# A change to a kernel

A Trainium2 kernel in raw Bass. Each change is traced through the code before it is run; then its result is given, and at the end why.

## The inputs

The reference program's inputs, by name, type and shape:

~~~text
L0_attn_x: float32 [8, 512, 256]
L0_attn_Wq: float32 [256, 256]
L0_attn_bq: float32 [256]
L0_attn_Wk: float32 [256, 256]
L0_attn_bk: float32 [256]
L0_attn_Wv: float32 [256, 256]
L0_attn_bv: float32 [256]
L0_attn_Wo: float32 [256, 256]
L0_attn_bo: float32 [256]
L0_ffn_w_gate: int32 [768, 256]
L0_ffn_w_up: int32 [768, 256]
L0_ffn_w_down: int32 [256, 768]
L1_attn_Wq: float32 [1024, 256]
L1_attn_Wk: float32 [1024, 256]
L1_attn_Wv: float32 [1024, 256]
L1_attn_Wo: float32 [256, 1024]
L1_ffn_W_r: float32 [256, 256]
L1_ffn_W_k: float32 [256, 256]
L1_ffn_W_v: float32 [256, 256]
L1_ffn_mu_r: float32 [256]
L1_ffn_mu_k: float32 [256]
~~~

## The kernel

This version passes the check below. Parts that the changes do not touch are left out, as marked.

~~~python
import numpy as np
import concourse.bass as bass
from concourse import mybir
from contextlib import ExitStack
F32 = mybir.dt.float32
F32R = mybir.dt.float32r
I32 = mybir.dt.int32
BF16 = mybir.dt.bfloat16
ALU = mybir.AluOpType
ACT = mybir.ActivationFunctionType
BATCH, T, D = 8, 512, 256
P = 128
NT = T // P
NC = D // P
EPS = 1e-5
BANK = 512
H0, HD0 = 16, 16
ROW0 = 64
KMAX = 3 * HD0
HID = 768
NM = HID // P
WSCALE = 1.0 / 127.0
H1, HD1 = 16, 64
F1 = H1 * HD1
NP1 = H1 // 2
CLAMP = 50.0
PAIRS = 8
PSLOTS = 3
UNITS = 5
MASKED = -1.0e30
class Signal:
    def __init__(self, sem, per, before=0):
        self.sem, self.per, self.before = sem, per, before
    def at(self, i, n):
        return i * self.per + n + self.before
class Ring:
    def __init__(self, banks, full, free, before=0):
        self.banks, self.full, self.free = banks, full, free
        full.before, free.before = before, before + len(banks)
    def bank(self, n):
        return self.banks[n % len(self.banks)]
    def claim(self, i, n):
        return self.free.at(i, n - len(self.banks) + 1)
    def arrived(self, i, n):
        return self.full.at(i, n + 1)
def unit_cols(e, kt):
    if kt == 0:
        return 2 * e, 0, 512
    if kt == 1:
        return 2 * e + 1, 0, 384
# ... lines 51 to 56 stand in the diff
    return {name: n for n, name in enumerate(names)}
def hold(nc, holder, ones):
    nc.gpsimd.tensor_tensor(holder, ones[:, 0:1], ones[:, 1:2], ALU.mult)
def mask_pair(pool, nc, probs, done):
    for part in (probs[:, :, 0:P], probs[:, 1:4:2, 384:512], probs[:, 4:5, 256:384]):
# ... lines 62 to 67 stand in the diff
    with ExitStack() as ctx:
        psum = ctx.enter_context(nc.psum_tensor("psum", [P, 8, BANK], F32))
        banks = [psum[:, b, :] for b in range(8)]
        ident = ctx.enter_context(nc.sbuf_tensor("ident", [P, P], F32))
        expo = ctx.enter_context(nc.sbuf_tensor("expo", [P, NT], F32))
        block = ctx.enter_context(nc.Block())
# ... lines 74 to 80 stand in the diff
        self.loaded = [sem(f"w_loaded{n}") for n in range(self.slots)]
        self.high_done, self.low_done = sem("w_hi"), sem("w_lo")
    def raw(self, n):
        src, _, _, integer = self.plan[n]
        dst = self.staging[n % self.slots][:, :src.shape[1]]
        return dst.bitcast(I32) if integer else dst
# ... lines 87 to 90 left out
    def high(self, act, n):
        act.wait_ge(self.loaded[n % self.slots], 16 * (n // self.slots + 1))
        self.nc.scalar.activation(self.plan[n][1], self.raw(n), ACT.Copy).then_inc(self.high_done, 1)
    def low(self, dve, n):
        dve.wait_ge(self.high_done, n + 1)
        self.nc.vector.tensor_tensor(self.plan[n][2], self.raw(n), self.plan[n][1].bitcast(F32),
                                     ALU.subtract).then_inc(self.low_done, 1)
class Norm:
    def __init__(self, nc, sb, sig, expo, name, count):
        self.nc, self.expo = nc, expo
# ... lines 101 to 109 left out
    def statistics(self, dve, i, n, src, eps):
# ... lines 111 to 118 left out
        nc.vector.tensor_scalar(self.veps[:], self.mv[:, :, 1], eps, None,
                                ALU.add).then_inc(self.var_ready.sem, 1)
# ... lines 121 to 130 left out
        last = nc.tensor.matmul(out, l(c), r(c), start=(k == 0), stop=(k == len(todo) - 1))
    return last
def token_major(nc, out, x, w, t, cols, chunks):
    return product(nc, out, [(lambda c, p=p: p[:, c, t * P:(t + 1) * P], lambda c, q=q: q[:, c, cols])
                             for p, q in split_terms(*x, *w)], chunks)
def width_major(nc, out, x, w, cols, chunks):
    return product(nc, out, [(lambda c, q=q: q[:, c, cols], lambda c, p=p: p[:, c, :])
                             for p, q in split_terms(*x, *w)], chunks)
def phase1(nc, block, ctx, memory, a, x_mid, tok, banks, ident, expo):
    def sb(name, shape, dt=F32):
        return memory.enter_context(nc.sbuf_tensor("l0_" + name, shape, dt))
    def sbr(name, shape, dt=F32):
        return memory.enter_context(nc.sbuf_tensor("l0_" + name, shape, dt, side="right"))
    def sem(name):
        return ctx.enter_context(nc.semaphore("l0_" + name))
    def sig(name, per):
        return Signal(sem(name), per)
# ... lines 148 to 168 left out
    att = sbr("att", [P, NT, D])
    yT = [sbr("yT" + s, [P, NC, T], F32R) for s in ("_hi", "_lo")]
    xn = sbr("xn", [P, NT, D])
    x1 = sbr("x1", [P, NT, D])
    gated = sbr("gated", [P, 2, T])
# ... lines 174 to 179 left out
    with nc.sbuf_tensor("l0_staging", [P, 2 * NM, T], F32, side="right") as raw:
# ... lines 181 to 183 left out
    staging = [raw[:].rearrange("p a b -> p (a b)")[:, s * HID:(s + 1) * HID] for s in range(slots)]
    with nc.sbuf_tensor("l0_probs", [P, PSLOTS, UNITS, BANK], F32) as probs:
# ... lines 186 to 189 left out
    xT = [sb("xT" + s, [P, NC, T], F32R) for s in ("_hi", "_lo")]
# ... lines 191 to 195 left out
    fill = [[] for _ in range(H0)]
    fill[0] = [("v", 1), ("x1_norm",)]
    fill[1] = [("x1_T", 0), ("x1_T", 1), ("v_bias", 0)]
    fill[3] = [("v_bias", 1)]
# ... lines 200 to 205 left out
    for step in range(4):
        for j in range(4):
            scores = [("score", 2 * (step - 1) + j - 2, u) for u in range(UNITS)] if j >= 2 and step >= 1 else []
# ... lines 209 to 215 left out
    last = [[("score", p, u) for u in range(UNITS)] for p in (6, 7)]
# ... lines 217 to 222 left out
    order = front + heads + [("x_T", t) for t in range(NT)] + [("x2_norm",), ("loaded",)]
# ... lines 224 to 233 left out
    def program(eng, pieces):
        run(pieces, [(first, 0)])
        run(pieces, [(first, 1), (attention, 0), (loading, 0)])
        with eng.Fori(1, BATCH - 1) as i:
            run(pieces, [(first, i + 1), (attention, i), (ffn, i - 1)])
        run(pieces, [(attention, BATCH - 1), (ffn, BATCH - 2)])
        tail_pieces[eng.engine] = pieces
# ... lines 241 to 257 left out
    du, su, eu = uses(d_names), uses(s_names), uses(e_names)
    ring_d = Ring(banks[0:3], sig("d_full", len(du)), sig("d_free", len(du)), before=NT)
    ring_s = Ring(banks[3:6], sig("s_full", len(su)), sig("s_free", len(su)))
# ... lines 261 to 281 left out
    masked = sig("masked", 3 * PAIRS)
# ... lines 283 to 288 left out
    consts = sem("consts")
# ... lines 290 to 301 left out
    weights = Weights(nc, sem, plan, staging)
# ... lines 303 to 315 left out
            sp.wait_ge(ring_d.full.sem, ring_d.arrived(i - 1, du["x_T", NT - 1]))
# ... lines 317 to 351 left out
        nc.gpsimd.affine_select(out=causal[:], in_=causal[:], compare_op=ALU.is_ge, fill=MASKED, base=0,
                                pattern=[[-1, P]], channel_multiplier=1).then_inc(consts, 1)
# ... lines 354 to 375 left out
                pool.wait_ge(ring_s.free.sem, ring_s.free.at(i, su["score", p, u] + 1))
# ... lines 377 to 413 left out
        def v(i, b):
            n = su["v", b]
            act.wait_ge(ring_s.full.sem, ring_s.arrived(i, n))
            nc.scalar.activation(v0[:, 2 * b:2 * b + 2, :, 0:HD0].rearrange("p t h r -> p (t h) r"),
                                 ring_s.bank(n).rearrange("p (h r) -> p h r", r=HD0), ACT.Copy).then_inc(ring_s.free.sem, 1)
# ... lines 419 to 449 left out
            def high(i, c):
                n = eu[name, c]
                act.wait_ge(ring_e.full.sem, ring_e.arrived(i, n))
                nc.scalar.activation(yT[0][:, c, :], ring_e.bank(n), ACT.Copy).then_inc(yT_hi.sem, 1)
# ... lines 454 to 468 left out
    def _(dve):
# ... lines 470 to 519 left out
        def out_T(i, g):
# ... lines 521 to 525 left out
            dst = att[:, :, 64 * g:64 * g + 64].rearrange("p t (j r) -> p t j r", r=HD0)
            nc.vector.tensor_tensor(dst, view[:, :, :, 0:HD0], rden[:].unsqueeze(3).broadcast_to([P, NT, 4, HD0]),
                                    ALU.mult).then_inc(ring_d.free.sem, 1)
        def y_T(name):
            def low(i, c):
                n = eu[name, c]
                dve.wait_ge(yT_hi.sem, yT_hi.at(i, (0 if name == "att_T" else NC) + c + 1))
                nc.vector.tensor_tensor(yT[1][:, c, :], ring_e.bank(n), yT[0][:, c, :].bitcast(F32),
                                        ALU.subtract).then_inc(ring_e.free.sem, 1)
# ... lines 535 to 542 left out
        def o_stats(i):
            dve.wait_ge(ring_e.free.sem, ring_e.free.at(i, eu["o", 1] + 1))
            norm_f.statistics(dve, i, 0, lambda t: xn[:, t, :], EPS)
        def o_norm(i):
# ... lines 547 to 559 left out
        def gate(i, m):
            dve.wait_ge(th_ready.sem, th_ready.at(i, m + 1))
            nc.vector.scalar_tensor_tensor(out=gated[:, m % 2, :], in0=gated[:, m % 2, :], scalar=1.0,
                                           in1=ring_e.bank(eu["gate", m]), op0=ALU.add,
                                           op1=ALU.mult).then_inc(ring_e.free.sem, 1)
        def hidden(i, m):
# ... lines 566 to 570 left out
            nc.vector.tensor_tensor(hid[:, m % 2, :], ring_e.bank(n), gated[:, m % 2, :], ALU.mult).then_inc(ring_e.free.sem, 1)
        unit = 2.0 / WSCALE ** 3
        half = lambda t: ring_e.bank(eu["down", t // 2])[:, (t % 2) * D:(t % 2 + 1) * D]
# ... lines 574 to 576 left out
        def x2_norm(i):
            dve.wait_ge(norm_f.rstd_ready.sem, norm_f.rstd_ready.at(i, 3))
            for t in range(NT):
                norm_f.apply(xn[:, t, :], half(t), t).then_inc((normed, ring_e.free)[t % 2].sem, 1)
# ... lines 581 to 586 left out
    def _(pe):
        pe.wait_ge(consts, 11)
        pe.wait_ge(identr_ready, 1)
        pe.wait_ge(weights.low_done, NC)
        def x_T(i, t):
# ... lines 592 to 597 left out
        def qk(i, t):
            n = su["qk", t]
            pe.wait_ge(ring_d.free.sem, ring_d.free.at(i - 1, du["x_T", t] + 1))
            pe.wait_ge(ring_s.free.sem, ring_s.claim(i, n))
            token_major(nc, ring_s.bank(n), xT, wqkv, t, slice(0, 2 * D), NC).then_inc(ring_s.full.sem, 1)
        def v(i, b):
            n = su["v", b]
            pe.wait_ge(ring_s.free.sem, ring_s.claim(i, n))
            for t in (2 * b, 2 * b + 1):
                last = token_major(nc, ring_s.bank(n)[:, (t % 2) * D:(t % 2 + 1) * D], xT, wqkv, t, slice(2 * D, 3 * D), NC)
            last.then_inc(ring_s.full.sem, 1)
# ... lines 609 to 619 left out
        def row_max(i, h):
            if h == 0:
                pe.wait_ge(ring_s.free.sem, ring_s.free.at(i, su["stack", NT - 1, "k", 1] + 1))
            rows = slice(ROW0 * (h % 2), ROW0 * (h % 2) + KMAX)
# ... lines 624 to 632 left out
        def max_T(i, g):
# ... lines 634 to 636 left out
            pe.wait_ge(ring_d.free.sem, ring_d.free.at(i, du["max", 4 * g + 3, 2] + 1))
# ... lines 638 to 640 left out
        def score(i, p, u):
# ... lines 642 to 645 left out
            rows = slice(ROW0 * (p % 2), ROW0 * (p % 2) + KMAX + 1)
            for e in range(2):
                at = 2 * (p // 2) + e
                for kt in range(NT):
                    unit, c0, c1 = unit_cols(e, kt)
# ... lines 651 to 654 left out
        def pv(i, g):
            n = du["pv", g]
            pe.wait_ge(ring_d.free.sem, ring_d.claim(i, n))
            pe.wait_ge(masked.sem, masked.at(i, 3 * (2 * g + 2)))
            for kt in range(NT):
                for j in range(4):
                    h = 4 * g + j
                    u, c0, c1 = unit_cols(j // 2, kt)
# ... lines 663 to 666 left out
        def out_T(i, g):
            n = du["outT", g]
            pe.wait_ge(ring_d.free.sem, ring_d.claim(i, n))
            pe.wait_ge(ring_d.free.sem, ring_d.free.at(i, du["pv", g] + 1))
# ... lines 671 to 673 left out
        def y_T(name, src):
            def transposes(i, c):
                n = eu[name, c]
                pe.wait_ge(ring_e.free.sem, ring_e.claim(i, n))
                if name == "att_T":
                    pe.wait_ge(ring_d.free.sem, ring_d.free.at(i, du["outT", 3] + 1))
# ... lines 680 to 692 left out
        def hidden_half(name, k):
            def products(i, m):
                n = eu[name, m]
                if name == "gate" and m == 0:
                    pe.wait_ge(ring_e.free.sem, ring_e.free.at(i, eu["x1_T", NC - 1] + 1))
                else:
                    pe.wait_ge(ring_e.free.sem, ring_e.claim(i, n))
                cols = slice(k * HID + m * P, k * HID + (m + 1) * P)
                width_major(nc, ring_e.bank(n), yT, wgu, cols, NC).then_inc(ring_e.full.sem, 1)
            return products
        def down(i, t):
# ... lines 704 to 708 left out
            last = token_major(nc, ring_e.bank(n)[:, (t % 2) * D:(t % 2 + 1) * D], hT, wd, t, slice(0, D), NM)
            if t % 2:
                last.then_inc(ring_e.full.sem, 1)
        program(pe, {"loaded": lambda i: pe.wait_ge(weights.low_done, len(plan)), "x_T": x_T, "qk": qk, "v": v, "stack": stack,
                     "max": row_max, "maxT": max_T, "score": score, "pv": pv,
# ... lines 714 to 720 stand in the diff
        return memory.enter_context(nc.sbuf_tensor("l1_" + name, shape, dt, side="right"))
    def sem(name):
        return ctx.enter_context(nc.semaphore("l1_" + name))
    def sig(name, per):
        return Signal(sem(name), per)
    wq = [sb("wq" + s, [P, NC, F1], F32R) for s in ("_hi", "_lo")]
    wk = [sb("wk" + s, [P, NC, F1], F32R) for s in ("_hi", "_lo")]
    wv = [sb("wv" + s, [P, NC, F1], F32R) for s in ("_hi", "_lo")]
    wo = [sb("wo" + s, [P, NP1, D], F32R) for s in ("_hi", "_lo")]
    wrkv = [sb("wrkv" + s, [P, NC, 3 * D], F32R) for s in ("_hi", "_lo")]
# ... lines 731 to 750 stand in the diff
    kact = [sbr("kact" + s, [P, NC, T], F32R) for s in ("_hi", "_lo")]
    sig_r = sbr("sig_r", [P, NT, D])
    relu = dx
    pool_holder = sb("pool_holder", [P, NP1])
    dve_holder = sb("dve_holder", [P, len(banks)])
# ... lines 756 to 783 stand in the diff
    first = {"x_stats", "x_norm", "x_T"}
    attention = {name for name, *_ in order} - mixing - first
    def run(pieces, stages):
        for name, *k in order:
# ... lines 788 to 791 left out
    high = lambda *numbers: [("high", n) for n in numbers]
    low = lambda *numbers: [("low", n) for n in numbers]
# ... lines 794 to 798 left out
    def program(eng, pieces):
        for name, *k in tail_order:
            if name in tail_pieces[eng.engine]:
                tail_pieces[eng.engine][name](BATCH - 1, *k)
            for added, *k in between.get((name, *k), []):
                if added in pieces:
                    pieces[added](0, *k)
        if "ready" in pieces:
            pieces["ready"]()
        run(pieces, [(first, 1), (attention, 0)])
        with eng.Fori(1, BATCH - 1) as i:
            run(pieces, [(first, i + 1), (attention, i), (mixing, i - 1)])
        run(pieces, [(attention, BATCH - 1), (mixing, BATCH - 2)])
# ... lines 812 to 826 stand in the diff
        if isinstance(j, int):
            following += [(j + 1, name) for name, *_ in s_uses]
        for it, name in following:
            if name == "none" or isinstance(it, int) and name in {0: mixing, BATCH: attention}.get(it, ()):
                count += 1
            else:
                break
        return count
    ring_o = Ring(banks[6:8], sig("o_full", len(ou)), sig("o_free", len(ou)))
# ... lines 836 to 839 left out
    xT_hi = sig("xT_hi", NT)
# ... lines 841 to 850 stand in the diff
    att_used = sig("att_used", NP1 - 2)
    normed = sig("normed", NT // 2 + NT)
    dx_ready = sig("dx_ready", NC)
# ... lines 854 to 863 stand in the diff
    for name, dst in (("wv1", wv), ("wq1", wq), ("wk1", wk), ("wrkv", wrkv)):
        for c in range(NC):
            plan.append((a[name][c * P:(c + 1) * P, :], dst[0][:, c, :], dst[1][:, c, :], False))
    for c in range(NP1):
        plan.append((a["wo1"][c * P:(c + 1) * P, :], wo[0][:, c, :], wo[1][:, c, :], False))
    weights = Weights(nc, sem, plan, staging)
    @block.sync
    def _(sp):
        tail_pieces[sp.engine]["attended"]()
        sp.dma_start(xin[:], tok(x_mid, 0)).then_inc(x_loaded.sem, 16)
# ... lines 874 to 877 left out
        def next_x(i):
            sp.wait_ge(ring_d.full.sem, ring_d.arrived(i - 1, du["x_T", NT - 1]))
            sp.dma_start(xin[:], tok(x_mid, i + 1)).then_inc(x_loaded.sem, 16)
        def store(i):
            sp.wait_ge(x4_ready.sem, x4_ready.at(i, 1))
            sp.dma_start(tok(a["out"], i), x3[:]).then_inc(x_stored.sem, 16)
        def residual(i, first=False):
            if not first:
                sp.wait_ge(x_stored.sem, x_stored.at(i, 0))
            sp.dma_start(x3[:], tok(x_mid, i)).then_inc(res_loaded.sem, 16)
# ... lines 888 to 896 left out
        sp.wait_ge(x_stored.sem, x_stored.at(BATCH, 0))
# ... lines 898 to 914 stand in the diff
                pool.wait_ge(summed.sem, summed.at(i, 3 * p + 2))
                nc.gpsimd.tensor_tensor(total[:, :, 2 * P:3 * P], total[:, :, 2 * P:3 * P], tile3, ALU.add).then_inc(summed.sem, 1)
        def att_low(i, p):
            pool.wait_ge(attT_hi.sem, attT_hi.at(i, p + 1))
            nc.gpsimd.tensor_tensor(attT[1][:, p % 2, :], att[p % 2][:], attT[0][:, p % 2, :].bitcast(F32),
                                    ALU.subtract).then_inc(att_split.sem, 1)
        def mixed(i, c):
            for k, dst in enumerate((mixr, mixk)):
# ... lines 923 to 936 stand in the diff
            "att_last": lambda i: att_low(i, NP1 - 1),
            "o_stats": lambda i: norm_f.gpsimd(pool, i, 0), "x3_stats": lambda i: norm_f.gpsimd(pool, i, 1),
            "mix": mixed, "kact": key, "x4_stats": lambda i: norm_f.gpsimd(pool, i, 2)})
    @block.scalar
    def _(act):
        def credit(i):
            act.dma_start(mu[:], a["mu"]).then_inc(c_loaded, 16)
            for b in range(len(ring_s.banks)):
                nc.scalar.activation(act_holder[:, b:b + 1], expo[:, 0:1], ACT.Copy).then_inc(ring_s.free.sem, 1)
        def x_T(i, t):
            n = du["x_T", t]
            act.wait_ge(ring_d.full.sem, ring_d.arrived(i - 1, n))
# ... lines 949 to 977 stand in the diff
            if p >= 2:
                act.wait_ge(att_used.sem, att_used.at(i, p - 1))
            nc.scalar.activation(attT[0][:, p % 2, :], att[p % 2][:], ACT.Copy).then_inc(attT_hi.sem, 1)
        def mixed(i, c):
# ... lines 982 to 1019 stand in the diff
        def x_norm(i):
# ... lines 1021 to 1023 left out
        def x_T(i, t):
            n = du["x_T", t]
            dve.wait_ge(xT_hi.sem, xT_hi.at(i, t + 1))
# ... lines 1027 to 1050 stand in the diff
                dve.wait_ge(att_split.sem, att_split.at(i, p - 1))
            dve.wait_ge(ring_d.full.sem, ring_d.arrived(i, n))
            nc.vector.reciprocal(att[p % 2][:], ring_d.bank(n)).then_inc(ring_d.free.sem, 1)
        def pv(i, p):
            n = du["pv", p]
            dve.wait_ge(ring_d.free.sem, ring_d.free.at(i, n))
            dve.wait_ge(ring_d.full.sem, ring_d.arrived(i, n))
            nc.vector.tensor_tensor(att[p % 2][:], att[p % 2][:], ring_d.bank(n), ALU.mult).then_inc(ring_d.free.sem, 1 + skipped(i, "pv", p))
        o_half = lambda t: ring_o.bank(t // 2)[:, (t % 2) * D:(t % 2 + 1) * D]
        def o_stats(i):
            dve.wait_ge(ring_o.full.sem, ring_o.arrived(i, 1))
            norm_f.statistics(dve, i, 0, o_half, EPS)
        def o_norm(i):
            dve.wait_ge(norm_f.rstd_ready.sem, norm_f.rstd_ready.at(i, 1))
            for t in range(NT):
                norm_f.apply(xn[:, t, :], o_half(t), t).then_inc((normed, ring_o.free)[t % 2].sem, 1)
            dve.wait_ge(res_loaded.sem, res_loaded.at(i, 16))
            dve.wait_ge(normed.sem, normed.at(i, NT // 2))
            dve.wait_ge(ring_o.free.sem, ring_o.free.at(i, 2))
            nc.vector.tensor_tensor(x3[:], x3[:], xn[:], ALU.add).then_inc(x3_ready.sem, 1)
        def x3_stats(i):
            dve.wait_ge(x3_ready.sem, x3_ready.at(i, 1))
            norm_f.statistics(dve, i, 1, lambda t: x3[:, t, :], EPS)
        def x3_norm(i):
            dve.wait_ge(norm_f.rstd_ready.sem, norm_f.rstd_ready.at(i, 2))
# ... lines 1076 to 1082 stand in the diff
                dve.wait_ge(mix_split.sem, mix_split.at(i, 2 * c))
# ... lines 1084 to 1099 stand in the diff
            for t in range(NT):
                norm_f.apply(xn[:, t, :], xn[:, t, :], t).then_inc(normed.sem, 1)
# ... lines 1102 to 1114 stand in the diff
            pe.wait_ge(ring_d.free.sem, ring_d.claim(i - 1, n))
            pe.wait_ge(xn_ready.sem, xn_ready.at(i, t + 1))
# ... lines 1117 to 1128 stand in the diff
                pe.wait_ge(ring_d.free.sem, ring_d.claim(i, n))
                width_major(nc, ring_d.bank(n), xT, w, slice(p * P, (p + 1) * P), NC).then_inc(ring_d.full.sem, 1)
            return products
# ... lines 1132 to 1159 stand in the diff
            pe.wait_ge(summed.sem, summed.at(i, 3 * p + 3))
# ... lines 1161 to 1167 stand in the diff
        def o(i, p):
            if p == 0:
                pe.wait_ge(ring_o.free.sem, ring_o.claim(i, 1))
            pe.wait_ge(att_split.sem, att_split.at(i, p + 1))
            for t in range(NT):
                terms = split_terms(*attT, *wo)
                for k, (l, r) in enumerate(terms):
                    ends = p == NP1 - 1 and t % 2 == 1 and k == len(terms) - 1
                    last = nc.tensor.matmul(ring_o.bank(t // 2)[:, (t % 2) * D:(t % 2 + 1) * D],
                                            l[:, p % 2, t * P:(t + 1) * P], r[:, p, :],
                                            start=(p == 0 and t % 2 == 0 and k == 0), stop=ends)
                if ends:
# ... lines 1180 to 1210 stand in the diff
    x = {k: np.asarray(v) for k, v in inputs.items()}
    theta = (1.0 / np.float32(10000.0) ** (np.arange(0, HD0, 2, dtype=np.float32) / HD0)).astype(np.float32)
# ... lines 1213 to 1231 left out
~~~

## The check

Each version is built for the chip and then run in the instruction-level simulator with its race detector on. The run must end, and the outputs must be finite and agree with the reference within bounds. A version can fail by a data race, a semaphore race, a deadlock, NaN or inf, wrong values, a read of memory that it has not written, or a refusal by the build. The simulator fills memory that was never written with NaN and refuses most reads of bytes that still belong to an earlier tile.

## Change 1, to the kernel above

~~~diff
--- before.py
+++ after.py
@@ -51,6 +51,10 @@
     if kt == 3:
         return 2 * e + 1, 384, 512
     return 4, 256 * e, 256 * e + 256
+PAIR_UNITS = ((0,), (3, 1), (2,))
+OFF1 = (0, 640, 1024, 512)
+ROWS1 = 1280
+STEP1 = 1536
 def split_terms(hi, lo, whi, wlo):
     return ((hi, whi), (lo, whi), (hi, wlo))
 def uses(names):
@@ -62,6 +66,9 @@
         n = part.shape[1]
         nc.gpsimd.affine_select(out=part, in_=part, compare_op=ALU.is_ge, fill=0.0, base=0,
                                 pattern=[[0, n], [1, P]], channel_multiplier=-1).then_inc(done.sem, 1)
+def mask_heads(nc, part, done):
+    nc.gpsimd.affine_select(out=part, in_=part, compare_op=ALU.is_ge, fill=0.0, base=0,
+                            pattern=[[0, part.shape[1]], [1, P]], channel_multiplier=-1).then_inc(done.sem, 1)
 def program(nc, a):
     x_mid = nc.dram_tensor("x_mid", (BATCH, T, D), F32, kind="Internal").ap()
     tok = lambda ap, i: ap[i].rearrange("(t p) d -> p t d", p=P)
@@ -74,7 +81,7 @@
         with ExitStack() as memory:
             tail = phase1(nc, block, ctx, memory, a, x_mid, tok, banks, ident, expo)
         with ExitStack() as memory:
-            phase2(nc, block, ctx, memory, a, x_mid, tok, banks, ident, expo, tail)
+            phase2(nc, block, ctx, memory, a, x_mid, tok, banks, psum, ident, expo, tail)
 class Weights:
     def __init__(self, nc, sem, plan, staging):
         self.nc, self.plan, self.staging, self.slots = nc, plan, staging, len(staging)
@@ -714,7 +721,7 @@
                      "outT": out_T, "att_T": y_T("att_T", att), "x1_T": y_T("x1_T", xn), "o": o, "gate": hidden_half("gate", 0),
                      "up": hidden_half("up", 1), "down": down})
     return [piece for piece in order if piece[0] in ffn], tail_pieces
-def phase2(nc, block, ctx, memory, a, x_mid, tok, banks, ident, expo, tail):
+def phase2(nc, block, ctx, memory, a, x_mid, tok, banks, psum, ident, expo, tail):
     def sb(name, shape, dt=F32):
         return memory.enter_context(nc.sbuf_tensor("l1_" + name, shape, dt))
     def sbr(name, shape, dt=F32):
@@ -731,20 +738,18 @@
     mu = sb("mu", [P, 2, NC])
     xin = sb("xin", [P, NT, D])
     xT = [sb("xT" + s, [P, NC, T], F32R) for s in ("_hi", "_lo")]
-    qs = sbr("qs", [P, 2, 2, T], F32R)
-    ks = sbr("ks", [P, 2, 2, T], F32R)
-    kl = sbr("kl", [P, 2, 2, T], F32R)
+    q1 = [sbr("q" + s, [P, 2, T], F32R) for s in ("_hi", "_lo")]
+    k1 = [sbr("k" + s, [P, 2, T], F32R) for s in ("_hi", "_lo")]
     v1 = sbr("v1", [P, NT, H1, HD1])
     ones = sb("ones", [P, HD1])
-    probs = sb("probs", [P, 2, UNITS, BANK])
     keysum = sbr("keysum", [P, 2, 2, T - P])
     att = (sbr("att0", [P, T]), sb("att1", [P, T]))
     attT = [sbr("attT" + s, [P, 2, T], F32R) for s in ("_hi", "_lo")]
     xn = sbr("xn", [P, NT, D])
     x3 = sbr("x3", [P, NT, D])
-    xs = sbr("xs", [P, NC, T + 1])
     dx = sbr("dx", [P, NC, T])
     mix = sbr("mix", [P, 2, T])
+    xs = sbr("xs", [P, NC, T + 1])
     mixk = [sbr("mixk" + s, [P, NC, T], F32R) for s in ("_hi", "_lo")]
     with ExitStack() as shared:
         mixr = [shared.enter_context(nc.sbuf_tensor("l1_mixr" + s, [P, NC, T], F32R, side="right")) for s in ("_hi", "_lo")]
@@ -756,28 +761,25 @@
     act_holder = sb("act_holder", [P, len(banks)])
     norm_x = Norm(nc, sb, sig, expo, "x", 1)
     norm_f = Norm(nc, sb, sig, expo, "f", 3)
+    probs = sb("probs", [P, 2, 2, STEP1])
     flat = probs[:].rearrange("p a b c -> p (a b c)")
-    staging = [flat[:, s * F1:(s + 1) * F1] for s in range(2 * UNITS * BANK // F1)]
-    values = [("v", t, b) for t in range(NT) for b in range(2)]
-    order = [("den_last",), ("o_second_last",)] + values[0:1] + [("pv_last",)] + values[1:2] + [("q", 0)] + values[2:3] + [("k", 0)] + values[3:4]
-    order += [("att_last",)] + values[4:6] + [("o_last",)] + [("o_stats",)]
-    early = {3: [("x3_T", 0)], 6: [("r", 1)]}
-    fill = {1: values[7:8] + [("o_norm",), ("x3_stats",)], 2: [("x3_norm",)], 3: [("x3_T", 1), ("mix", 0)], 4: [("mix", 1)],
-            5: [("r", 0), ("x_stats",)], 6: [("key", 0), ("x_norm",)], 7: [("key", 1)]}
+    staging = [flat[:, s * F1:(s + 1) * F1] for s in range(5)]
+    order = [("den_last",), ("o_second_last",), ("v", 0), ("pv_last",), ("q", 0), ("v", 1), ("k", 0)]
+    order += [("att_last",), ("v", 2), ("o_last",), ("o_stats",)]
+    fill = {1: [("v", 3), ("o_norm",), ("x3_stats",)], 2: [("x3_norm",)], 3: [("x3_T",), ("mix", 0)], 4: [("mix", 1)],
+            5: [("r",), ("x_stats",)], 6: [("key",), ("x_norm",)]}
     for step in range(1, NP1 + 1):
-        scores = [("score", step - 1, u) for u in range(UNITS)]
+        scores = [("score", step - 1, u) for u in range(len(PAIR_UNITS))]
         projected = [("q", step), ("k", step)] if step < NP1 else []
-        order += scores[0:2] + projected[0:1] + scores[2:4]
-        order += [("kact", step - 7)] if step >= 7 else []
+        order += scores[0:2] + projected[0:1] + scores[2:3]
+        order += [("kact",)] if step == NP1 - 1 else []
         order += [("att", step - 3)] if step >= 3 else []
         order += [("o", step - 4)] if step >= 4 else []
-        order += early.get(step, [])
-        order += projected[1:2] + (values[6:7] if step == 1 else []) + scores[4:5]
+        order += projected[1:2]
         order += fill.get(step, [])
         order += [("den", step - 2)] if step >= 2 else []
         order += [("pv", step - 2)] if step >= 2 else []
-        order += [("out", 0)] if step == NP1 else []
-    order += [("att", NP1 - 2), ("out", 1), ("x_T", 0), ("x_T", 1), ("x_T", 2), ("o", NP1 - 3), ("x_T", 3)]
+    order += [("out",), ("att", NP1 - 2), ("x_T", 0), ("x_T", 1), ("x_T", 2), ("o", NP1 - 3), ("x_T", 3)]
     order += [("x4_stats",), ("x4_norm",)]
     mixing = {"o_second_last", "pv_last", "den_last", "att_last", "o_last", "o_stats", "o_norm", "x3_stats", "x3_norm", "x3_T",
               "mix", "r", "key", "kact", "out", "x4_stats", "x4_norm"}
@@ -812,15 +814,15 @@
         run(pieces, [(mixing, BATCH - 1)])
     du = uses([u for u in order if u[0] in ("x_T", "q", "k", "pv", "den")] + [("den", NP1 - 1), ("pv", NP1 - 1)])
     s_uses = [u for u in order if u[0] in ("v", "score", "x3_T", "r", "key", "out")]
-    s_uses += [("none",)] * (-len(s_uses) % 3)
+    s_uses += [("none",)] * (-len(s_uses) % 2)
     su = uses(s_uses)
     ou = uses([("o", 0), ("o", 1)])
-    ring_d = Ring(banks[0:3], sig("d_full", len(du)), sig("d_free", len(du)), before=NT + 2)
+    ring_d = Ring(banks[0:2], sig("d_full", len(du)), sig("d_free", len(du)), before=NT + 2)
     def skipped(i, name, k):
         if not isinstance(i, int):
             return 0
         return {(0, "x_T", NT - 1): 2, (BATCH - 1, "pv", NP1 - 2): NT}.get((i, name, k), 0)
-    ring_s = Ring(banks[3:6], sig("s_full", len(s_uses)), sig("s_free", len(s_uses)))
+    ring_s = Ring([psum[:, 2:4, :], psum[:, 4:6, :]], sig("s_full", len(s_uses)), sig("s_free", len(s_uses)))
     def counted(j, *use):
         count = 1
         following = [(j, name) for name, *_ in s_uses[su[use] + 1:]]
@@ -841,10 +843,9 @@
     yn_ready = sig("yn_ready", NT)
     x3_ready = sig("x3_ready", 1)
     x4_ready = sig("x4_ready", 1)
-    proj_hi = sig("proj_hi", 4 * NP1)
-    k_twice = sig("k_twice", 2 * NP1)
+    proj_hi = sig("proj_hi", 2 * NP1)
     exped = sig("exped", 2 * NP1)
-    masked = sig("masked", 3 * NP1)
+    masked = sig("masked", 2 * NP1)
     summed = sig("summed", 3 * NP1)
     attT_hi = sig("attT_hi", NP1)
     att_split = sig("att_split", NP1)
@@ -854,10 +855,10 @@
     mix_ready = sig("mix_ready", 2 * NC)
     mix_hi = sig("mix_hi", 2 * NC)
     mix_split = sig("mix_split", 2 * NC)
-    gated = sig("gated", 2)
-    sq_ready = sig("sq_ready", NC)
-    kact_hi = sig("kact_hi", NC)
-    kact_split = sig("kact_split", NC)
+    gated = sig("gated", 1)
+    sq_ready = sig("sq_ready", 1)
+    kact_hi = sig("kact_hi", 1)
+    kact_split = sig("kact_split", 1)
     c_loaded = sem("c_loaded")
     consts = sem("consts")
     plan = []
@@ -898,17 +899,19 @@
     @block.gpsimd
     def _(pool):
         def score(i, p, u):
-            if u == UNITS - 1:
+            rows = probs[:, p % 2, :, :]
+            if u == len(PAIR_UNITS) - 1:
                 pool.wait_ge(exped.sem, exped.at(i, 2 * p + 2))
                 hold(nc, pool_holder[:, p:p + 1], expo)
-                mask_pair(pool, nc, probs[:, p % 2, :, :], masked)
-                tile0, tile1 = probs[:, p % 2, 0:3:2, P:T], probs[:, p % 2, 1:4:2, 0:T - P]
-                tile2 = probs[:, p % 2, 4, :].rearrange("p (e q) -> p e q", e=2)
-                tile3 = probs[:, p % 2, 1:4:2, T - P:T]
+                flat = probs[:, p % 2, :, :].rearrange("p e c -> p (e c)")
+                mask_heads(nc, flat.rearrange("p (n q) -> p n q", q=BANK)[:, :, 0:P], masked)
+                mask_heads(nc, rows[:, :, OFF1[1]:OFF1[1] + P], masked)
+                tile0, tile1, tile2, tile3 = (rows[:, :, OFF1[kt]:OFF1[kt] + T - max(kt, 1) * P] for kt in range(NT))
+                tile0 = rows[:, :, P:T]
                 total = keysum[:, p % 2, :, :]
                 if p >= 2:
                     pool.wait_ge(ring_d.full.sem, ring_d.arrived(i, du["den", p - 2]))
-                pool.wait_ge(masked.sem, masked.at(i, 3 * p + 3))
+                pool.wait_ge(masked.sem, masked.at(i, 2 * p + 2))
                 nc.gpsimd.tensor_tensor(total, tile0, tile1, ALU.add).then_inc(summed.sem, 1)
                 pool.wait_ge(summed.sem, summed.at(i, 3 * p + 1))
                 nc.gpsimd.tensor_tensor(total[:, :, P:3 * P], total[:, :, P:3 * P], tile2, ALU.add).then_inc(summed.sem, 1)
@@ -923,14 +926,12 @@
                 pool.wait_ge(mix_hi.sem, mix_hi.at(i, 2 * c + k + 1))
                 nc.gpsimd.tensor_tensor(dst[1][:, c, :], mix[:, k, :], dst[0][:, c, :].bitcast(F32),
                                         ALU.subtract).then_inc(mix_split.sem, 1)
-        def key(i, c):
-            pool.wait_ge(kact_hi.sem, kact_hi.at(i, c + 1))
-            nc.gpsimd.tensor_tensor(kact[1][:, c, :], relu[:, c, :], kact[0][:, c, :].bitcast(F32),
-                                    ALU.subtract).then_inc(kact_split.sem, 1)
+        def key(i):
+            pool.wait_ge(kact_hi.sem, kact_hi.at(i, 1))
+            nc.gpsimd.tensor_tensor(kact[1][:], relu[:], kact[0][:].bitcast(F32), ALU.subtract).then_inc(kact_split.sem, 1)
         def constants(i):
             tail_pieces[pool.engine]["hidden_done"]()
             nc.gpsimd.memset(ones[:], 1.0).then_inc(consts, 1)
-            nc.gpsimd.memset(kl[:].bitcast(F32), 0.0).then_inc(consts, 1)
             nc.gpsimd.memset(xs[:, :, 0:1], 0.0).then_inc(consts, 1)
         program(pool, {
             "constants": constants, "x_stats": lambda i: norm_x.gpsimd(pool, i, 0), "score": score, "att": att_low,
@@ -949,29 +950,28 @@
             nc.scalar.activation(xT[0][:, :, t * P:(t + 1) * P],
                                  ring_d.bank(n)[:, 0:NC * P].rearrange("p (c q) -> p c q", c=NC),
                                  ACT.Copy).then_inc(xT_hi.sem, 1)
-        def v(i, t, b):
-            n = su["v", t, b]
+        def v(i, t):
+            n = su["v", t]
             act.wait_ge(ring_s.full.sem, ring_s.arrived(i, n))
-            nc.scalar.activation(v1[:, t, 8 * b:8 * b + 8, 0:HD1], ring_s.bank(n).rearrange("p (h r) -> p h r", r=HD1),
-                                 ACT.Copy).then_inc(ring_s.free.sem, counted(i, "v", t, b))
+            nc.scalar.activation(v1[:, t, :, :].rearrange("p h r -> p (h r)"), ring_s.bank(n).rearrange("p b c -> p (b c)"),
+                                 ACT.Copy).then_inc(ring_s.free.sem, counted(i, "v", t))
         def projected(name, dst):
             def high(i, p):
                 n = du[name, p]
                 act.wait_ge(ring_d.full.sem, ring_d.arrived(i, n))
-                for e in range(2):
-                    half = slice(64 * e, 64 * e + 64)
-                    nc.scalar.activation(dst[half, p % 2, e, :], ring_d.bank(n)[half, :], ACT.Copy).then_inc(proj_hi.sem, 1)
+                nc.scalar.activation(dst[:, p % 2, :], ring_d.bank(n), ACT.Copy).then_inc(proj_hi.sem, 1)
             return high
         def score(i, p, u):
             if u == 0 and p >= 2:
                 act.wait_ge(ring_d.full.sem, ring_d.arrived(i, du["pv", p - 2]))
             n = su["score", p, u]
+            c0, c1 = u * BANK, min((u + 1) * BANK, ROWS1)
             act.wait_ge(ring_s.full.sem, ring_s.arrived(i, n))
-            nc.scalar.activation(probs[:, p % 2, u, :], ring_s.bank(n), ACT.Tanh,
+            nc.scalar.activation(probs[:, p % 2, :, c0:c1], ring_s.bank(n)[:, :, 0:c1 - c0], ACT.Tanh,
                                  scale=HD1 ** -0.5 / CLAMP).then_inc(ring_s.free.sem, counted(i, "score", p, u))
-            if u >= UNITS - 2:
-                part = probs[:, p % 2, 0:3, :] if u == UNITS - 2 else probs[:, p % 2, 3:5, :]
-                act.wait_ge(ring_s.free.sem, ring_s.free.at(i, su["score", p, 2 if u == UNITS - 2 else u] + 1))
+            if u >= 1:
+                part = probs[:, p % 2, :, 0:c1] if u == 1 else probs[:, p % 2, :, c0:c1]
+                act.wait_ge(ring_s.free.sem, ring_s.free.at(i, n + 1))
                 nc.scalar.activation(part, part, ACT.Exp, scale=CLAMP).then_inc(exped.sem, 1)
         def att_high(i, p):
             act.wait_ge(ring_d.free.sem, ring_d.free.at(i, du["pv", p] + 1))
@@ -982,38 +982,38 @@
             for k, dst in enumerate((mixr, mixk)):
                 act.wait_ge(mix_ready.sem, mix_ready.at(i, 2 * c + k + 1))
                 nc.scalar.activation(dst[0][:, c, :], mix[:, k, :], ACT.Copy).then_inc(mix_hi.sem, 1)
-        def receptance(i, b):
-            n = su["r", b]
+        def receptance(i):
+            n = su[("r",)]
             act.wait_ge(ring_s.full.sem, ring_s.arrived(i + 1, n))
-            nc.scalar.activation(sig_r[:, 2 * b:2 * b + 2, :].rearrange("p t d -> p (t d)"), ring_s.bank(n), ACT.Tanh,
-                                 scale=0.5).then_inc(ring_s.free.sem, counted(i + 1, "r", b))
-        def x3_T(i, c):
-            n = su["x3_T", c]
+            nc.scalar.activation(sig_r[:].rearrange("p t d -> p (t d)"), ring_s.bank(n).rearrange("p b c -> p (b c)"), ACT.Tanh,
+                                 scale=0.5).then_inc(ring_s.free.sem, counted(i + 1, "r"))
+        def x3_T(i):
+            n = su[("x3_T",)]
             act.wait_ge(ring_s.full.sem, ring_s.arrived(i + 1, n))
-            nc.scalar.activation(xs[:, c, 1:T + 1], ring_s.bank(n), ACT.Copy).then_inc(ring_s.free.sem, counted(i + 1, "x3_T", c))
-        def out(i, b):
-            n = su["out", b]
+            nc.scalar.activation(xs[:, :, 1:T + 1], ring_s.bank(n), ACT.Copy).then_inc(ring_s.free.sem, counted(i + 1, "x3_T"))
+        def out(i):
+            n = su[("out",)]
             act.wait_ge(ring_s.full.sem, ring_s.arrived(i + 1, n))
-            nc.scalar.activation(mix[:, b, :], ring_s.bank(n), ACT.Copy).then_inc(ring_s.free.sem, counted(i + 1, "out", b))
-        def relu_key(i, c):
-            n = su["key", c]
+            nc.scalar.activation(mix[:], ring_s.bank(n), ACT.Copy).then_inc(ring_s.free.sem, counted(i + 1, "out"))
+        def relu_key(i):
+            n = su[("key",)]
             act.wait_ge(ring_s.full.sem, ring_s.arrived(i + 1, n))
-            nc.scalar.activation(relu[:, c, :], ring_s.bank(n), ACT.Relu).then_inc(ring_s.free.sem, counted(i + 1, "key", c))
-        def key(i, c):
-            act.wait_ge(sq_ready.sem, sq_ready.at(i, c + 1))
-            nc.scalar.activation(kact[0][:, c, :], relu[:, c, :], ACT.Copy).then_inc(kact_hi.sem, 1)
-        program(act, {"credit": credit, "high": lambda i, n: weights.high(act, n), "x_T": x_T, "v": v, "q": projected("q", qs),
-                      "k": projected("k", ks), "score": score, "att": att_high,
+            nc.scalar.activation(relu[:], ring_s.bank(n), ACT.Relu).then_inc(ring_s.free.sem, counted(i + 1, "key"))
+        def key(i):
+            act.wait_ge(sq_ready.sem, sq_ready.at(i, 1))
+            nc.scalar.activation(kact[0][:], relu[:], ACT.Copy).then_inc(kact_hi.sem, 1)
+        program(act, {"credit": credit, "high": lambda i, n: weights.high(act, n), "x_T": x_T, "v": v, "q": projected("q", q1[0]),
+                      "k": projected("k", k1[0]), "score": score, "att": att_high,
                       "att_last": lambda i: att_high(i, NP1 - 1),
                       "x3_T": x3_T, "mix": mixed, "r": receptance, "key": relu_key, "kact": key, "out": out})
     @block.vector
     def _(dve):
         def credit(i):
-            for b, ring in enumerate((ring_d, ring_d, ring_d, ring_o, ring_o)):
+            for b, ring in enumerate((ring_d, ring_d, ring_o, ring_o)):
                 nc.vector.memset(dve_holder[:, b:b + 1], 0.0).then_inc(ring.free.sem, 1)
         def ready():
             dve.wait_ge(c_loaded, 16)
-            dve.wait_ge(consts, 3)
+            dve.wait_ge(consts, 2)
         def x_stats(i):
             dve.wait_ge(x_loaded.sem, x_loaded.at(i, 16))
             norm_x.statistics(dve, i, 0, lambda t: xin[:, t, :], EPS)
@@ -1027,24 +1027,13 @@
             cols = slice(t * P, (t + 1) * P)
             nc.vector.tensor_tensor(xT[1][:, :, cols], ring_d.bank(n)[:, 0:NC * P].rearrange("p (c q) -> p c q", c=NC),
                                     xT[0][:, :, cols].bitcast(F32), ALU.subtract).then_inc(ring_d.free.sem, 1 + skipped(i, "x_T", t))
-        def q(i, p):
-            n, slot = du["q", p], p % 2
-            dve.wait_ge(proj_hi.sem, proj_hi.at(i, 4 * p + 2))
-            for e in range(2):
-                half, other = slice(64 * e, 64 * e + 64), slice(64 - 64 * e, 128 - 64 * e)
-                low = nc.vector.tensor_tensor(qs[other, slot, e, :], ring_d.bank(n)[half, :], qs[half, slot, e, :].bitcast(F32),
-                                              ALU.subtract)
-            low.then_inc(ring_d.free.sem, 1)
-        def k(i, p):
-            n, slot = du["k", p], p % 2
-            halves = [(slice(64 * e, 64 * e + 64), slice(64 - 64 * e, 128 - 64 * e)) for e in range(2)]
-            dve.wait_ge(proj_hi.sem, proj_hi.at(i, 4 * p + 4))
-            for e, (half, other) in enumerate(halves):
-                low = nc.vector.tensor_tensor(kl[half, slot, e, :], ring_d.bank(n)[half, :], ks[half, slot, e, :].bitcast(F32),
-                                              ALU.subtract)
-            low.then_inc(ring_d.free.sem, 1)
-            for e, (half, other) in enumerate(halves):
-                nc.vector.tensor_copy(ks[other, slot, e, :], ks[half, slot, e, :].bitcast(F32)).then_inc(k_twice.sem, 1)
+        def projected(name, x, place):
+            def low(i, p):
+                n = du[name, p]
+                dve.wait_ge(proj_hi.sem, proj_hi.at(i, 2 * p + place))
+                nc.vector.tensor_tensor(x[1][:, p % 2, :], ring_d.bank(n), x[0][:, p % 2, :].bitcast(F32),
+                                        ALU.subtract).then_inc(ring_d.free.sem, 1)
+            return low
         def den(i, p):
             n = du["den", p]
             if p >= 2:
@@ -1076,7 +1065,7 @@
             for t in range(NT):
                 norm_f.apply(xn[:, t, :], x3[:, t, :], t).then_inc(yn_ready.sem, 1)
         def mixed(i, c):
-            dve.wait_ge(ring_s.free.sem, ring_s.free.at(i + 1, su["x3_T", c] + 1))
+            dve.wait_ge(ring_s.free.sem, ring_s.free.at(i + 1, su[("x3_T",)] + 1))
             nc.vector.tensor_tensor(dx[:, c, :], xs[:, c, 1:T + 1], xs[:, c, 0:T], ALU.subtract).then_inc(dx_ready.sem, 1)
             dve.wait_ge(dx_ready.sem, dx_ready.at(i, c + 1))
             if c >= 1:
@@ -1084,16 +1073,16 @@
             for k in range(2):
                 nc.vector.scalar_tensor_tensor(out=mix[:, k, :], in0=dx[:, c, :], scalar=mu[:, k, c:c + 1],
                                                in1=xs[:, c, 0:T], op0=ALU.mult, op1=ALU.add).then_inc(mix_ready.sem, 1)
-        def key(i, c):
-            dve.wait_ge(ring_s.free.sem, ring_s.free.at(i + 1, su["key", c] + 1))
-            nc.vector.tensor_tensor(relu[:, c, :], relu[:, c, :], relu[:, c, :], ALU.mult).then_inc(sq_ready.sem, 1)
-        def out(i, b):
-            dve.wait_ge(ring_s.free.sem, ring_s.free.at(i + 1, su["out", b] + 1))
-            nc.vector.scalar_tensor_tensor(out=xn[:, 2 * b:2 * b + 2, :].rearrange("p t d -> p (t d)"),
-                                           in0=sig_r[:, 2 * b:2 * b + 2, :].rearrange("p t d -> p (t d)"), scalar=1.0,
-                                           in1=mix[:, b, :], op0=ALU.add, op1=ALU.mult).then_inc(gated.sem, 1)
+        def key(i):
+            dve.wait_ge(ring_s.free.sem, ring_s.free.at(i + 1, su[("key",)] + 1))
+            nc.vector.tensor_tensor(relu[:], relu[:], relu[:], ALU.mult).then_inc(sq_ready.sem, 1)
+        def out(i):
+            dve.wait_ge(ring_s.free.sem, ring_s.free.at(i + 1, su[("out",)] + 1))
+            nc.vector.scalar_tensor_tensor(out=xn[:].rearrange("p t d -> p (t d)"), in0=sig_r[:].rearrange("p t d -> p (t d)"),
+                                           scalar=1.0, in1=mix[:].rearrange("p b c -> p (b c)"), op0=ALU.add,
+                                           op1=ALU.mult).then_inc(gated.sem, 1)
         def x4_stats(i):
-            dve.wait_ge(gated.sem, gated.at(i, 2))
+            dve.wait_ge(gated.sem, gated.at(i, 1))
             norm_f.statistics(dve, i, 2, lambda t: xn[:, t, :], 4 * EPS)
         def x4_norm(i):
             dve.wait_ge(norm_f.rstd_ready.sem, norm_f.rstd_ready.at(i, 3))
@@ -1102,13 +1091,13 @@
             dve.wait_ge(normed.sem, normed.at(i, NT // 2 + NT))
             nc.vector.tensor_tensor(x3[:], x3[:], xn[:], ALU.add).then_inc(x4_ready.sem, 1)
         program(dve, {"credit": credit, "ready": ready, "low": lambda i, n: weights.low(dve, n), "x_stats": x_stats,
-                      "x_norm": x_norm, "x_T": x_T, "q": q, "k": k, "den": den, "den_last": lambda i: den(i, NP1 - 1),
+                      "x_norm": x_norm, "x_T": x_T, "q": projected("q", q1, 1), "k": projected("k", k1, 2), "den": den, "den_last": lambda i: den(i, NP1 - 1),
                       "pv": pv, "pv_last": lambda i: pv(i, NP1 - 1), "o_stats": o_stats, "o_norm": o_norm, "x3_stats": x3_stats, "x3_norm": x3_norm,
                       "mix": mixed, "key": key, "out": out, "x4_stats": x4_stats, "x4_norm": x4_norm})
     @block.tensor
     def _(pe):
         def ready():
-            pe.wait_ge(consts, 3)
+            pe.wait_ge(consts, 2)
             pe.wait_ge(weights.low_done, len(plan))
         def x_T(i, t):
             n = du["x_T", t]
@@ -1117,12 +1106,14 @@
             for c in range(NC):
                 last = nc.tensor.transpose(ring_d.bank(n)[:, c * P:(c + 1) * P], xin[:, t, c * P:(c + 1) * P], ident[:])
             last.then_inc(ring_d.full.sem, 1 + skipped(i, "x_T", t))
-        def v(i, t, b):
-            n = su["v", t, b]
+        def v(i, t):
+            n = su["v", t]
             if n == 0:
                 pe.wait_ge(ring_d.free.sem, ring_d.free.at(i - 1, du["x_T", NT - 1] + 1))
             pe.wait_ge(ring_s.free.sem, ring_s.claim(i, n))
-            token_major(nc, ring_s.bank(n), xT, wv, t, slice(b * BANK, (b + 1) * BANK), NC).then_inc(ring_s.full.sem, counted(i, "v", t, b))
+            for b in range(2):
+                last = token_major(nc, ring_s.bank(n)[:, b, :], xT, wv, t, slice(b * BANK, (b + 1) * BANK), NC)
+            last.then_inc(ring_s.full.sem, counted(i, "v", t))
         def projected(name, w):
             def products(i, p):
                 n = du[name, p]
@@ -1132,28 +1123,26 @@
         def score(i, p, u):
             slot, n = p % 2, su["score", p, u]
             if u == 0:
-                pe.wait_ge(k_twice.sem, k_twice.at(i, 2 * p + 2))
+                pe.wait_ge(ring_d.free.sem, ring_d.free.at(i, du["k", p] + 1))
             pe.wait_ge(ring_s.free.sem, ring_s.claim(i, n))
-            for e in range(2):
-                for kt in range(NT):
-                    unit, c0, c1 = unit_cols(e, kt)
-                    if unit == u:
-                        bank = ring_s.bank(n)[:, c0:c1]
-                        nc.tensor.matmul(bank, ks[:, slot, e, kt * P:(kt + 1) * P], qs[:, slot, e, kt * P:T],
-                                         start=True, stop=False)
-                        last = nc.tensor.matmul(bank, kl[:, slot, e, kt * P:(kt + 1) * P], qs[:, slot, e, kt * P:T],
-                                                start=False, stop=True)
+            terms = ((k1[0], q1[0]), (k1[0], q1[1]), (k1[1], q1[0]))
+            for kt in PAIR_UNITS[u]:
+                c0 = OFF1[kt] - u * BANK
+                for k, (l, r) in enumerate(terms):
+                    for e in range(2):
+                        half = slice(64 * e, 64 * e + 64)
+                        last = nc.tensor.matmul(ring_s.bank(n)[:, e, c0:c0 + T - kt * P], l[half, slot, kt * P:(kt + 1) * P],
+                                                r[half, slot, kt * P:T], start=(k == 0), stop=(k == len(terms) - 1))
             last.then_inc(ring_s.full.sem, counted(i, "score", p, u))
         def pv(i, p):
             n = du["pv", p]
-            pe.wait_ge(masked.sem, masked.at(i, 3 * p + 3))
+            pe.wait_ge(masked.sem, masked.at(i, 2 * p + 2))
             pe.wait_ge(ring_d.free.sem, ring_d.claim(i, n))
             for kt in range(NT):
                 for e in range(2):
-                    u, c0, c1 = unit_cols(e, kt)
                     last = nc.tensor.matmul(ring_d.bank(n)[64 * e:64 * e + 64, kt * P:T], v1[:, kt, 2 * p + e, :],
-                                            probs[:, p % 2, u, c0:c1], start=(kt == 0), stop=(kt == NT - 1),
-                                            tile_position=(0, 64 * e))
+                                            probs[:, p % 2, e, OFF1[kt]:OFF1[kt] + T - kt * P], start=(kt == 0),
+                                            stop=(kt == NT - 1), tile_position=(0, 64 * e))
             last.then_inc(ring_d.full.sem, 1 + skipped(i, "pv", p))
         def den(i, p):
             n = du["den", p]
@@ -1161,7 +1150,7 @@
             pe.wait_ge(ring_d.free.sem, ring_d.claim(i, n))
             for cols in (slice(0, P), slice(P, T)):
                 for e in range(2):
-                    weights = keysum[:, p % 2, e, :] if cols.start else probs[:, p % 2, unit_cols(e, 0)[0], cols]
+                    weights = keysum[:, p % 2, e, :] if cols.start else probs[:, p % 2, e, cols]
                     last = nc.tensor.matmul(ring_d.bank(n)[64 * e:64 * e + 64, cols], ones[:], weights,
                                             start=True, stop=True, tile_position=(0, 64 * e))
             last.then_inc(ring_d.full.sem, 1)
@@ -1180,31 +1169,34 @@
                     last.then_inc(ring_o.full.sem, 1)
             if p < NP1 - 2:
                 last.then_inc(att_used.sem, 1)
-        def x3_T(i, c):
-            n = su["x3_T", c]
+        def x3_T(i):
+            n = su[("x3_T",)]
             pe.wait_ge(ring_s.free.sem, ring_s.claim(i + 1, n))
             pe.wait_ge(yn_ready.sem, yn_ready.at(i, NT))
-            for t in range(NT):
-                last = nc.tensor.transpose(ring_s.bank(n)[:, t * P:(t + 1) * P], xn[:, t, c * P:(c + 1) * P], ident[:])
-            last.then_inc(ring_s.full.sem, counted(i + 1, "x3_T", c))
+            for c in range(NC):
+                for t in range(NT):
+                    last = nc.tensor.transpose(ring_s.bank(n)[:, c, t * P:(t + 1) * P], xn[:, t, c * P:(c + 1) * P], ident[:])
+            last.then_inc(ring_s.full.sem, counted(i + 1, "x3_T"))
         def tokens(name, x, cols, ready, count):
-            def products(i, b):
-                n = su[name, b]
+            def products(i):
+                n = su[(name,)]
                 pe.wait_ge(ring_s.free.sem, ring_s.claim(i + 1, n))
                 pe.wait_ge(ready.sem, ready.at(i, count))
-                for t in (2 * b, 2 * b + 1):
-                    last = token_major(nc, ring_s.bank(n)[:, (t % 2) * D:(t % 2 + 1) * D], x, wrkv, t, cols, NC)
-                last.then_inc(ring_s.full.sem, counted(i + 1, name, b))
+                for t in range(NT):
+                    last = token_major(nc, ring_s.bank(n)[:, t // 2, (t % 2) * D:(t % 2 + 1) * D], x, wrkv, t, cols, NC)
+                last.then_inc(ring_s.full.sem, counted(i + 1, name))
             return products
-        def key(i, c):
-            n = su["key", c]
+        def key(i):
+            n = su[("key",)]
             pe.wait_ge(ring_s.free.sem, ring_s.claim(i + 1, n))
-            width_major(nc, ring_s.bank(n), mixk, wrkv, slice(D + c * P, D + (c + 1) * P), NC).then_inc(ring_s.full.sem, counted(i + 1, "key", c))
+            for c in range(NC):
+                last = width_major(nc, ring_s.bank(n)[:, c, :], mixk, wrkv, slice(D + c * P, D + (c + 1) * P), NC)
+            last.then_inc(ring_s.full.sem, counted(i + 1, "key"))
         program(pe, {"ready": ready, "x_T": x_T, "v": v, "q": projected("q", wq), "k": projected("k", wk), "score": score, "pv": pv,
                      "den": den, "pv_last": lambda i: pv(i, NP1 - 1), "den_last": lambda i: den(i, NP1 - 1),
                      "o": o, "o_second_last": lambda i: o(i, NP1 - 2), "o_last": lambda i: o(i, NP1 - 1), "x3_T": x3_T, "key": key,
                      "r": tokens("r", mixr, slice(0, D), mix_split, 2 * NC),
-                     "out": tokens("out", kact, slice(2 * D, 3 * D), kact_split, NC)})
+                     "out": tokens("out", kact, slice(2 * D, 3 * D), kact_split, 1)})
 def kernel(**inputs):
     import concourse.bacc as bacc
     from concourse.bass_utils import run_bass_kernel_spmd
~~~

### Trace

1. Hunks in order.
 - New constants `PAIR_UNITS`, `OFF1`, `ROWS1`, `STEP1`, and a `mask_heads` helper.
 - `psum` is handed to `phase2`.
 - `qs`/`ks`/`kl` become `q1`/`k1`; `xs` moves; `probs` becomes `[P, 2, 2, 1536]` and is allocated later.
 - `order` has whole-tile `("v", t)` and three score units per pair.
 - `ring_d` gets banks 0-1; `ring_s` gets two slots, banks 2-3 and 4-5.
 - `proj_hi`, `masked`, `gated`, `sq_ready`, `kact_*` are resized and `k_twice` goes.
 - Pool: masks and key sums on the new layout, whole-tile `key`, one memset fewer.
 - ACT: two-bank reads in `v`, `score`, `receptance`, `x3_T`, `out`, `relu_key`.
 - DVE: `projected` low, whole-tile `key` and `out`.
 - PE: two-bank products, row-split scores, new `probs` indices.

2. Score layout. `OFF1 = (0, 640, 1024, 512)` with widths 512, 384, 256, 128 gives 0-512, 640-1024, 1024-1280, 512-640. Unit 0 holds kt 0. Unit 1 holds kt 3 at bank columns 0-128 and kt 1 at 128-512. Unit 2 holds kt 2 at 0-256. ACT writes 0-512, 512-1024 and 1024-1280, so every column later read has been written; 1280-1536 is never read.

3. Masks. The six 512-column rows of `flat` begin at 0, 512 and 1024 of each head, which are the diagonals of kt 0, 3, 2. The second call covers 640-768, the diagonal of kt 1. That makes two increments per pair, and `masked` has `2 * NP1`. The sums use `tile0` 128-512, `tile1` 640-1024, `tile2` 1024-1280 and `tile3` 512-640, with widths 384, 384, 256, 128 against `total`. They agree.

4. Does the row-split score put two row tiles into one PSUM bank? `ring_s.bank(n)[:, e, ...]` sends e = 0 to the slot's first bank and e = 1 to its second, while `half` selects rows 0-63 or 64-127. The PSUM page of the Trainium skill says different row tiles writing one bank at once collide; here each row tile has its own bank. In unit 1, the start of kt 1 clears written-bits after the group of kt 3 has ended, and clearing does not touch data.

5. Ring counts. `du` has 4 + 8 + 8 + 8 + 8 = 36 uses, even. `s_uses` has 4 + 24 + 4 = 32, even, so no "none" is added. The first `x_T` claim is -36 + (30 - 2 + 1) + 8 = 1, and DVE gives two credits to `ring_d`. ACT gives `len(ring_s.banks)` = 2. `proj_hi` gains 2 per pair; DVE waits at 2p + 1 and 2p + 2. `consts` gains 2, and both `ready` functions wait for 2.

6. Without `k_twice`, is the PE's score ordered after all of q and k? It waits `ring_d.free.at(i, du["k", p] + 1)`, which DVE reaches only after both lows, and each low waited on `proj_hi`. For reuse of a slot, ACT's `high(p)` waits on products issued after `score(p-2, 2)`, and the Trainium skill's TensorE page has matmuls completing in program order. So overwriting `q1` or `k1` is ordered.

7. Bank 2 moves from phase 1's DVE-read ring to phase 2's `ring_s`. ACT's credit alone would not show that DVE has finished with it. The PE, however, already waited for phase 1's `du["outT", 3] + 1` in `att_T`, before any `v` of phase 2. Ordered.

8. `probs` reuse: `score(p, 0)` on ACT waits for pv p-2. For p = 0 and 1, the PE issues the score products after the previous batch's pv 6 and `pv_last`, so `ring_s.full` carries that order.

9. Now `v1`, a single buffer `[P, NT, H1, HD1]` carried over batches. The new head of the order is `("den_last",), ("o_second_last",), ("v", 0), ("pv_last",), ("q", 0), ("v", 1)`. Which bytes does `("v", 0)` write? ACT executes `nc.scalar.activation(v1[:, t, :, :].rearrange("p h r -> p (h r)"), ...)`: for t = 0, all sixteen heads of token tile 0. Before the change, the use ahead of `pv_last` was `("v", 0, 0)`, which wrote only `8 * b:8 * b + 8`, heads 0-7; heads 8-15 came after `pv_last`.

 `pv_last` calls `pv(i, NP1 - 1)`. Its matmuls read `v1[:, kt, 2 * p + e, :]` with p = 7, heads 14 and 15 for kt 0 to 3. In a pass `[(first, i + 1), (attention, i), (mixing, i - 1)]` that read belongs to batch i - 1, while `("v", 0)` belongs to batch i.

10. Is there a wait between them? First loop trip, i = 1. The PE issues the `v` products for t = 0, whose last matmul increments `ring_s.full` to 1 * 32 + 1 = 33. Only then comes `pv(0, 7)`, waiting on `masked` and a claim on `ring_d.free`. ACT's whole guard in `v(1, 0)` is `act.wait_ge(ring_s.full.sem, ring_s.arrived(i, n))`, with n = 0, so 33. That value is reached before `pv_last` has read anything. ACT has no `pv_last` piece, and its `o_second_last` does not exist either, so no printed wait makes ACT see `du["pv", 7]` before writing. The only later ACT wait on it is in `att_last`, after the write.

 In the reverse direction, `pv_last` waits for nothing ACT does after that copy: its claim is for a `ring_d` slot two uses back, and `masked` is the old batch's. The copy into `v1[:, 0, 14:16, :]` and the stationary read of the same bytes are therefore unordered.

11. Other trips. In batch 0 `mixing` is not run, so the first pass has no conflict. Trips i = 1, a middle trip 4 (full at 129), and the pass with `(attention, 7), (mixing, 6)` all repeat it. `("v", 1)` stands after `pv_last` on the PE; its `full` increment follows the pv matmuls, so tiles 1 to 3 are ordered. Only tile 0 is exposed.

12. Remaining places. `relu` aliases `dx`, and ACT's whole-tile Relu follows the PE's `r`, which waited for `mix_split` 4, by which point both `mixed` reads of `dx` are complete. `out` overwrites `mix` after the same wait. Single-count `gated`, `sq_ready`, `kact_hi` and `kact_split` match their `.at(i, 1)` waits. Five staging slots of 1024 take 5120 of 6144 columns. The placement of `probs` relative to phase 1's still-live buffers depends on lines left out.

13. Forecast. The met fault is the unordered write of token tile 0's values for heads 14 and 15 by ACT against the PE's `pv_last` read, at the first trip of the loop. Wrong values in batch i - 1 could follow from it, since the new batch's values may be used, but the missing order exists on every schedule and the race detector should report it first. The rest of the change holds in the printed lines.

Verdict before the run: it fails with a data race (chance of passing: 4 in 100).

### Result

The version failed with a data race.

~~~text
RaceCondition: Single-core race (core 0)
WRITE(l1_v1) without proper synchronization with prior op READ(l1_v1) which is PE instruction #5273, but this WRITE is only synchronized with PE instructions through #5272.
Prior Instruction I-8000 :  PE Matmult wait:S[l1_d_free]>=R[PE_tmp_7974] out=[dt.float32@psum_set+512:[[4096, 64], [1, 512]]] in=[dt.float32@l1_probs_set+3072:[[6144, 128], [1, 512]], dt.float32@l1_v1_set+896:[[4096, 128], [1, 64]]] start_tensor_calc=True stop_tensor_calc=False tile_size=(128, 64) tile_position=(0, 0) 
Current Instruction I-5741 : ACT Activation wait:S[l1_s_full]>=R[Activation_tmp_5738] out=[dt.float32@l1_v1_set:[[4096, 128], [1, 1024]]] in=[dt.float32@psum_set+1024:[[4096, 128], [1, 1024]], 0, 1, 0] func=ActivationFunctionType.Copy  update:S[l1_s_free]++1
~~~

## Trying a fix

Steps 9 and 10 found it: I-8000, PE #5273, reads l1_v1 from 896, head 14, while ACT's I-5741 overwrites 1024 columns with only l1_s_full, through #5272. Putting pv_last before ("v", 0) makes that existing wait cover the read without another semaphore.

~~~diff
--- before.py
+++ after.py
@@ -765,5 +765,5 @@
     flat = probs[:].rearrange("p a b c -> p (a b c)")
     staging = [flat[:, s * F1:(s + 1) * F1] for s in range(5)]
-    order = [("den_last",), ("o_second_last",), ("v", 0), ("pv_last",), ("q", 0), ("v", 1), ("k", 0)]
+    order = [("den_last",), ("o_second_last",), ("pv_last",), ("v", 0), ("q", 0), ("v", 1), ("k", 0)]
     order += [("att_last",), ("v", 2), ("o_last",), ("o_stats",)]
     fill = {1: [("v", 3), ("o_norm",), ("x3_stats",)], 2: [("x3_norm",)], 3: [("x3_T",), ("mix", 0)], 4: [("mix", 1)],
~~~

ACT's wait for the v 0 product now follows every matmul of pv_last, and matmuls complete in order. The ring numbering stays, since both filters keep their sequences. The claim of pv_last asks for the same ring_d.free count as v 0 did, and den_last already needed the masks, so no new deadlock is expected. The main risk is a second fault in the mixing pieces, first run in this trip. Chance of passing: 88 in 100.

The patched version passed the check.

The run confirms that moving `("pv_last",)` forward removes the race, and the simulator reports no second fault; the patched version was not run on a chip. It cures the fault. The two-bank `v` copy stays whole, but the PE no longer issues tile 0's products ahead of `pv_last`. Tiles 1 to 3 already stood after it, so no other place needs mending. The change's other hunks were not tested alone.

## Why change 1 failed

A write into a buffer carried across loop trips must be ordered after the previous trip's last read of the same bytes. A wait on a matmul's increment covers the matmuls issued up to that one and none issued after it, since the Trainium skill's TensorE page has matmuls complete in program order. Before the change, the split at `8 * b` kept heads 14 and 15 out of the early copy. On a chip (not run) nothing in the failing version orders the copy against the read, so those heads could use the next batch's values.

The trace in hindsight. The forecast before the run of change 1 was right, and steps 9 and 10 decided it.

Step 12 left the placement of `probs` open, because it rests on left-out lines. The patched version keeps that allocation and passed, which settles it for the simulator.

To carry over. When a change merges per-half copies into one copy over a single buffer carried across loop trips, recheck each use placed before the previous trip's last reader: the wider write may reach bytes that the half never touched.
